# A change to a kernel

A Trainium2 kernel in Tile. Each change is traced through the code before it is run; then its result is given, and at the end why.

## The reference

~~~python
import numpy as np
import jax
import jax.numpy as jnp
def _softmax(x, axis=-1):
    return jax.nn.softmax(x, axis=axis)
def _gelu(x):
    return jax.nn.gelu(x, approximate=True)
def _silu(x):
    return jax.nn.silu(x)
def _sigmoid(x):
    return jax.nn.sigmoid(x)
def _layernorm(x, axis=-1, eps=1e-05):
    m = jnp.mean(x, axis=axis, keepdims=True)
    v = jnp.var(x, axis=axis, keepdims=True)
    return (x - m) / jnp.sqrt(v + eps)
def _scatter_add(tgt, idx, src, axis=0):
    return tgt.at[idx].add(src)
def _segment_sum(src, seg, n):
    return jax.ops.segment_sum(src, seg, n)
kernel_name = 'mk_macaron_d1_jaxref_r4_e671de'
def setup_inputs(seed: int=0):
    np.random.seed(seed)
    _w = jnp.asarray
    def _L0_attn_setup():
        import jax, jax.numpy as jnp
        import numpy as np
        EMB, HEADS = (256, 16)
        S = EMB // HEADS
        key = jax.random.key(seed)
        ks = jax.random.split(key, 7)
        b, t = (2, 512)
        sc = 0.02
        return {'x': jax.random.normal(ks[0], (b, t, EMB), jnp.float32), 'W_down': jax.random.normal(ks[1], (EMB, EMB), jnp.float32) * sc, 'tokeys': jax.random.normal(ks[2], (HEADS, S, S), jnp.float32) * sc, 'toqueries': jax.random.normal(ks[3], (HEADS, S, S), jnp.float32) * sc, 'tovalues': jax.random.normal(ks[4], (HEADS, S, S), jnp.float32) * sc, 'W_unify': jax.random.normal(ks[5], (EMB, EMB), jnp.float32) * sc, 'b_unify': jax.random.normal(ks[6], (EMB,), jnp.float32) * sc}
    _L0_attn_in = _L0_attn_setup()
    def _L0_ffn_setup():
        import jax, jax.numpy as jnp
        import numpy as np
        E = 8
        C = 320
        D = 256
        H = 1024
        B, S = (4, 512)
        key = jax.random.key(seed)
        ks = jax.random.split(key, 12)
        sc = 0.02
        return {'input': jax.random.normal(ks[0], (B, S, D), jnp.float32), 'router_w': jax.random.normal(ks[1], (D, E), jnp.float32) * sc, 'router_b': jnp.zeros((E,), jnp.float32), 'w1': jax.random.normal(ks[2], (E, D, H), jnp.float32) * sc, 'b1': jnp.zeros((E, H), jnp.float32), 'w2': jax.random.normal(ks[3], (E, H, D), jnp.float32) * sc, 'b2': jnp.zeros((E, D), jnp.float32), 'ow1': jax.random.normal(ks[4], (D, H), jnp.float32) * sc, 'ob1': jnp.zeros((H,), jnp.float32), 'ow2': jax.random.normal(ks[5], (H, D), jnp.float32) * sc, 'ob2': jnp.zeros((D,), jnp.float32)}
    _L0_ffn_in = _L0_ffn_setup()
    _d = {'L0_attn_x': _L0_attn_in['x'], 'L0_attn_W_down': _L0_attn_in['W_down'], 'L0_attn_tokeys': _L0_attn_in['tokeys'], 'L0_attn_toqueries': _L0_attn_in['toqueries'], 'L0_attn_tovalues': _L0_attn_in['tovalues'], 'L0_attn_W_unify': _L0_attn_in['W_unify'], 'L0_attn_b_unify': _L0_attn_in['b_unify'], 'L0_ffn_router_w': _L0_ffn_in['router_w'], 'L0_ffn_router_b': _L0_ffn_in['router_b'], 'L0_ffn_w1': _L0_ffn_in['w1'], 'L0_ffn_b1': _L0_ffn_in['b1'], 'L0_ffn_w2': _L0_ffn_in['w2'], 'L0_ffn_b2': _L0_ffn_in['b2'], 'L0_ffn_ow1': _L0_ffn_in['ow1'], 'L0_ffn_ob1': _L0_ffn_in['ob1'], 'L0_ffn_ow2': _L0_ffn_in['ow2'], 'L0_ffn_ob2': _L0_ffn_in['ob2']}
    _x0 = _d['L0_attn_x']
    _d['L0_attn_x'] = jax.random.normal(jax.random.fold_in(jax.random.key(seed), 1), (8, 1024, 256), dtype=_x0.dtype)
    del _x0
    return _d
def reference(L0_attn_x, L0_attn_W_down, L0_attn_tokeys, L0_attn_toqueries, L0_attn_tovalues, L0_attn_W_unify, L0_attn_b_unify, L0_ffn_router_w, L0_ffn_router_b, L0_ffn_w1, L0_ffn_b1, L0_ffn_w2, L0_ffn_b2, L0_ffn_ow1, L0_ffn_ob1, L0_ffn_ow2, L0_ffn_ob2):
    def _L0_attn_ref(x, W_down, tokeys, toqueries, tovalues, W_unify, b_unify):
        import jax, jax.numpy as jnp
        import numpy as np
        EMB, HEADS = (256, 16)
        S = EMB // HEADS
        b, t, e = x.shape
        h, s = (HEADS, S)
        scale = s ** (-0.25)
        xd = (x @ W_down).reshape(b, t, h, s)
        keys = jnp.einsum('bthk,hik->bthi', xd, tokeys) * scale
        queries = jnp.einsum('bthk,hik->bthi', xd, toqueries) * scale
        values = jnp.einsum('bthk,hik->bthi', xd, tovalues)
        dot = jnp.einsum('bqhs,bkhs->bhqk', queries, keys)
        attn = jax.nn.softmax(dot, axis=-1)
        out = jnp.einsum('bhqk,bkhs->bqhs', attn, values).reshape(b, t, e)
        return out @ W_unify + b_unify
    def _L0_ffn_ref(input, router_w, router_b, w1, b1, w2, b2, ow1, ob1, ow2, ob2):
        import jax, jax.numpy as jnp
        import numpy as np
        E = 8
        C = 320
        D = 256
        H = 1024
        B, S = (4, 512)
        Bq, Sq, Dq = input.shape
        N = Bq * Sq
        xf = input.reshape(N, Dq)
        probs = jax.nn.softmax(xf @ router_w + router_b, axis=-1)
        eid = jnp.argmax(probs, axis=-1)
        onehot = jax.nn.one_hot(eid, E, dtype=xf.dtype)
        rank = (jnp.cumsum(onehot, axis=0)[jnp.arange(N), eid] - 1.0).astype(jnp.int32)
        valid = rank < C
        pos = jnp.where(valid, rank, 0)
        vmask = valid.astype(xf.dtype)[:, None]
        buf = jnp.zeros((E, C, Dq), xf.dtype).at[eid, pos].add(xf * vmask)
        h = jax.nn.relu(jnp.einsum('ecd,edh->ech', buf, w1) + b1[:, None, :])
        y = jnp.einsum('ech,ehd->ecd', h, w2) + b2[:, None, :]
        y_tok = y[eid, pos] * vmask
        yov = jax.nn.relu(xf @ ow1 + ob1) @ ow2 + ob2
        out = y_tok + yov * (1.0 - vmask)
        return out.reshape(Bq, Sq, Dq)
    x = L0_attn_x
    x = x + 0.5 * _L0_ffn_ref(_layernorm(x, axis=-1), L0_ffn_router_w, L0_ffn_router_b, L0_ffn_w1, L0_ffn_b1, L0_ffn_w2, L0_ffn_b2, L0_ffn_ow1, L0_ffn_ob1, L0_ffn_ow2, L0_ffn_ob2)
    x = x + _L0_attn_ref(_layernorm(x, axis=-1), L0_attn_W_down, L0_attn_tokeys, L0_attn_toqueries, L0_attn_tovalues, L0_attn_W_unify, L0_attn_b_unify)
    x = x + 0.5 * _L0_ffn_ref(_layernorm(x, axis=-1), L0_ffn_router_w, L0_ffn_router_b, L0_ffn_w1, L0_ffn_b1, L0_ffn_w2, L0_ffn_b2, L0_ffn_ow1, L0_ffn_ob1, L0_ffn_ow2, L0_ffn_ob2)
    return x
_drawn_inputs = setup_inputs
def setup_inputs(seed=0):
    import zlib
    import numpy as np
    out = dict(_drawn_inputs(seed))
    spreads = {'L0_ffn_router_b': (0.0, 0.1),
     'L0_ffn_b1': (0.0, 0.285),
     'L0_ffn_b2': (0.0, 0.1),
     'L0_ffn_ob1': (0.0, 0.1),
     'L0_ffn_ob2': (0.0, 0.1)}
    factors = {'L0_attn_W_down': 8.0,
     'L0_attn_tokeys': 8.0,
     'L0_attn_toqueries': 8.0,
     'L0_attn_tovalues': 8.0,
     'L0_attn_W_unify': 8.0,
     'L0_attn_b_unify': 7.205}
    for name, (base, spread) in spreads.items():
        noise = np.random.default_rng([zlib.crc32(name.encode()), seed]).standard_normal(out[name].shape)
        drawn = base * np.exp(spread * noise) if base else spread * noise
        out[name] = jnp.asarray(drawn.astype(out[name].dtype))
    for name, factor in factors.items():
        out[name] = (out[name] * factor).astype(out[name].dtype)
    return out
~~~

## The kernel

This version passes the check below. Parts that the changes do not touch are left out, as marked.

~~~python
from contextlib import ExitStack, contextmanager
import concourse.bass as bass
import concourse.tile as tile
from concourse import mybir
from concourse._compat import with_exitstack
from concourse.ap import dram_disjoint_views
# ... lines 7 to 12 stand in the diff
P = 128
B, T, D = 8, 1024, 256
N = B * T
NT = N // P
TB = T // P
KC = D // P
E, CAP, H = 8, 320, 1024
MC = H // P
SLOTS = E * CAP
HEADS, S = 16, 16
G = HEADS // 4
EPS = 1e-5
@with_exitstack
def macaron(
    ctx: ExitStack, tc, x_in, w_down, bdq, bdk, bdv, wu, b_unify,
    router_w, router_b, w1, b1t, w2, b2, ow1, ob1t, ow2, ob2, out,
):
    nc = tc.nc
    PSUM, DRAM = bass.MemoryType.PSUM, bass.MemoryType.DRAM
    const = ctx.enter_context(tc.tile_pool(name="const", bufs=1))
    dram = ctx.enter_context(tc.tile_pool(name="dram", bufs=1, space=DRAM))
    psum = {}
    def big(name):
        return psum["big"].tile([P, 1024], F32, tag="big", name=name)
    def acc(name):
        return psum["acc"].tile([P, 512], F32, tag="acc", name=name)
    @contextmanager
    def two_sizes(name):
        with tc.tile_pool(
            name=f"{name}_big", bufs=3, space=PSUM, reuse_waits="tile"
        ) as psum["big"], tc.tile_pool(
            name=f"{name}_acc", bufs=2, space=PSUM, reuse_waits="tile"
        ) as psum["acc"]:
            yield
    xs = []
    for b in range(B):
        xb = const.tile([P, TB, D], F32, tag=f"x{b}", name=f"x{b}")
        nc.sync.dma_start(
            out=xb, in_=x_in[b].rearrange("(t p) d -> p t d", p=P)
        )
        xs.append(xb)
    def xt(t):
        return xs[t // TB][:, t % TB, :]
    def load(name, src, shape, pool=const):
        t = pool.tile(shape, F32, tag=name, name=name)
        nc.scalar.dma_start(out=t, in_=src)
        return t
    rw_sb = load("rw", router_w.rearrange("(k p) e -> p k e", p=P), [P, KC, E])
    rb_sb = load("rb", router_b.partition_broadcast(P), [P, E])
    b1_sb = load("b1", b1t, [P, E * MC])
    ob1_sb = load("ob1", ob1t, [P, MC])
    ob2_sb = load("ob2", ob2.partition_broadcast(P), [P, D])
    ident = const.tile([P, P], F32, tag="ident", name="ident")
    make_identity(nc, ident)
    ones = const.tile([P, P], F32, tag="ones", name="ones")
    nc.gpsimd.memset(ones, 1.0)
    before = const.tile([P, P], F32, tag="before", name="before")
    nc.gpsimd.affine_select(
# ... lines 71 to 78 stand in the diff
        nc.gpsimd.memset(desc[:, e : e + 1], float(E - e))
        nc.gpsimd.memset(first[:, e : e + 1], float(e * CAP))
    zero = const.tile([P, D], F32, tag="zero", name="zero")
    nc.gpsimd.memset(zero, 0.0)
    bufs, ys = [], []
    for f in range(2):
        buf = dram.tile([SLOTS, D], F32, tag=f"buf{f}", name=f"buf{f}")
        y = dram.tile([SLOTS + 1, D], F32, tag=f"y{f}", name=f"y{f}")
        nc.sync.dma_start(
            out=buf.rearrange("(r p) d -> p r d", p=P),
            in_=zero.unsqueeze(1).to_broadcast([P, SLOTS // P, D]),
        )
        nc.sync.dma_start(out=y[SLOTS : SLOTS + 1, :], in_=zero[0:1, :])
        bufs.append(buf)
        ys.append(y)
    small = ctx.enter_context(tc.tile_pool(name="small", bufs=3))
    def norm_stats(name, b, mean, rstd):
        st = small.tile([P, TB, 6], F32, tag="st", name=f"st_{name}")
        mv = small.tile([P, TB, 2], F32, tag="mv", name=f"mv_{name}")
        for t in range(TB):
            nc.vector.bn_stats(st[:, t, :], xs[b][:, t, :])
            nc.vector.bn_aggr(mv[:, t, :], st[:, t, :])
        nc.vector.tensor_copy(mean, mv[:, :, 0])
        v = small.tile([P, TB], F32, tag="v", name=f"v_{name}")
        nc.vector.tensor_scalar(v, mv[:, :, 1], EPS, None, ALU.add)
        half = small.tile([P, TB], I32, tag="half", name=f"half_{name}")
        nc.vector.tensor_single_scalar(
            half, v.bitcast(I32), 1, ALU.logical_shift_right
        )
        yi = small.tile([P, TB], I32, tag="yi", name=f"yi_{name}")
        nc.vector.tensor_scalar(
            yi, half, -1.0, float(0x5F3759DF), ALU.mult, ALU.add
        )
        y = yi.bitcast(F32)
        for i in range(4):
            a = small.tile([P, TB], F32, tag="a", name=f"a_{name}_{i}")
            nc.vector.tensor_tensor(a, y, y, ALU.mult)
            nc.vector.scalar_tensor_tensor(a, a, -0.5, v, ALU.mult, ALU.mult)
            to = rstd if i == 3 else small.tile(
                [P, TB], F32, tag="yn", name=f"yn_{name}_{i}"
# ... lines 119 to 127 stand in the diff
        ps = big(f"pt_{name}").rearrange("p (k c) -> p k c", k=KC)
        at = 0
        for r, n in rows:
            for k in range(KC):
                nc.tensor.transpose(
                    ps[:, k, at : at + n], r[:n, k * P : (k + 1) * P], ident[:n, :n]
                )
            at += n
        to = pool.tile([P, KC, width], F32, tag=tag, name=name)
        nc.scalar.copy(to, ps[:, :, :width])
        return to
    class Layer:
        def __init__(self, f):
            self.f = f
            def kept(name, shape, dtype=F32):
                return const.tile(shape, dtype, tag=f"{name}{f}", name=f"{name}{f}")
            self.mean = kept("mean", [P, NT])
            self.rstd = kept("rstd", [P, NT])
            self.logits = const.tile([P, NT, E], F32, tag="logits", name=f"logits{f}")
            self.slot = kept("slot", [P, NT], I32)
            self.over = kept("over", [P, NT])
        def of(self, t):
            return self.mean[:, t : t + 1], self.rstd[:, t : t + 1]
        def route(self, pool, b):
            sl = slice(b * TB, (b + 1) * TB)
            norm_stats(f"f{self.f}_{b}", b, self.mean[:, sl], self.rstd[:, sl])
            pl = acc(f"pl_{self.f}_{b}")
            for q in range(TB // 4):
                ts = range(b * TB + 4 * q, b * TB + 4 * q + 4)
                xnt = transposed(
                    pool, "xnt", f"rT_{self.f}_{b}_{q}",
                    [(normed(pool, "xn", f"rn_{self.f}_{t}", t, *self.of(t)), P) for t in ts],
                )
                for i in range(4):
                    at = (4 * q + i) * E
                    for k in range(KC):
                        nc.tensor.matmul(
                            pl[:, at : at + E],
                            lhsT=xnt[:, k, i * P : (i + 1) * P],
                            rhs=rw_sb[:, k, :],
                            start=(k == 0),
                            stop=(k == KC - 1),
                        )
            nc.vector.tensor_tensor(
                self.logits[:, sl, :],
                pl[:, : TB * E].rearrange("p (t e) -> p t e", e=E),
                rb_sb.unsqueeze(1).to_broadcast([P, TB, E]),
                ALU.add,
            )
        def assign(self, pool):
            f = self.f
            def wide(name):
                return pool.tile([P, NT, E], F32, tag="wide", name=f"{name}{f}")
            def one(name):
                return pool.tile([P, NT], F32, tag="one", name=f"{name}{f}")
            def over_e(a):
                return a.unsqueeze(2).to_broadcast([P, NT, E])
            def over_t(a):
                return a.unsqueeze(1).to_broadcast([P, NT, E])
            top = one("top")
            nc.vector.tensor_reduce(top, self.logits, AX.X, ALU.max)
            hot = wide("hot")
            nc.vector.tensor_tensor(hot, self.logits, over_e(top), ALU.is_equal)
            nc.vector.tensor_tensor(hot, hot, over_t(desc), ALU.mult)
            best = one("best")
            nc.vector.tensor_reduce(best, hot, AX.X, ALU.max)
# ... lines 194 to 198 left out
            nc.tensor.matmul(total, lhsT=ones, rhs=flat, start=True, stop=True)
# ... lines 200 to 206 left out
            while step < NT:
                nxt = wide(f"run{step}_")
                nc.vector.tensor_copy(nxt[:, :step, :], run[:, :step, :])
                nc.vector.tensor_tensor(
                    nxt[:, step:, :], run[:, step:, :], run[:, : NT - step, :], ALU.add
# ... lines 212 to 214 left out
            nc.vector.tensor_tensor(
                place, run, inside.rearrange("p (t e) -> p t e", e=E), ALU.add
            )
            nc.vector.tensor_tensor(place, place, hot, ALU.mult)
            rank = one("rank")
            nc.vector.tensor_reduce(rank, place, AX.X, ALU.add)
            nc.vector.tensor_tensor(hot, hot, over_t(first), ALU.mult)
            row = one("row")
            nc.vector.tensor_reduce(row, hot, AX.X, ALU.add)
            nc.vector.tensor_tensor(row, row, rank, ALU.add)
            valid = one("valid")
            nc.vector.tensor_scalar(valid, rank, float(CAP), None, ALU.is_lt)
            nc.vector.scalar_tensor_tensor(
                row, row, -float(SLOTS), valid, ALU.add, ALU.mult
            )
            nc.vector.tensor_scalar(self.slot, row, float(SLOTS), None, ALU.add)
            nc.vector.tensor_scalar(self.over, valid, -0.5, 0.5, ALU.mult, ALU.add)
        def at(self, t):
            return bass.IndirectOffsetOnAxis(ap=self.slot[:, t : t + 1], axis=0)
        def dispatch(self, pool):
            views = dram_disjoint_views(bufs[self.f], NT)
            for t in range(NT):
                xn = normed(pool, "send", f"send_{self.f}_{t}", t, *self.of(t))
                nc.gpsimd.indirect_dma_start(
                    out=views[t], out_offset=self.at(t), in_=xn, in_offset=None,
                    bounds_check=SLOTS - 1, oob_is_err=False,
                )
        def hidden(self, pool, tag, name, wa, xnt, width, bias):
            hs = []
            for m in range(0, MC, 2):
                ps = big(f"ph_{name}_{m}")
                for i in range(2):
                    for k in range(KC):
                        nc.tensor.matmul(
                            ps[:, i * 512 : i * 512 + width],
                            lhsT=wa[:, k, (m + i) * P : (m + i + 1) * P],
                            rhs=xnt[:, k, :],
                            start=(k == 0),
                            stop=(k == KC - 1),
                        )
                h = pool.tile([P, 2, width], F32, tag=tag, name=f"h_{name}_{m}")
                nc.scalar.activation(
                    h[:, 0, :], ps[:, :width], AF.Relu, bias=bias[:, m : m + 1]
                )
                nc.vector.tensor_scalar(
                    h[:, 1, :], ps[:, 512 : 512 + width], bias[:, m + 1 : m + 2], 0.0,
                    ALU.add, ALU.max,
# ... lines 262 to 264 left out
        def expert(self, pool, e):
            name = f"{self.f}_{e}"
            wa = pool.tile([P, KC, H], F32, tag="wa", name=f"wa_{name}")
            wb = pool.tile([P, MC, D], F32, tag="wb", name=f"wb_{name}")
            nc.sync.dma_start(out=wa, in_=w1[e].rearrange("(k p) f -> p k f", p=P))
            nc.sync.dma_start(out=wb, in_=w2[e].rearrange("(m p) d -> p m d", p=P))
            bb = pool.tile([P, D], F32, tag="bb", name=f"bb_{name}")
            nc.sync.dma_start(out=bb, in_=b2[e].partition_broadcast(P))
            nc.gpsimd.tensor_scalar(bb, bb, 0.5, None, ALU.mult)
            rows = []
            for c in range(0, CAP, P):
                n = min(P, CAP - c)
                r = pool.tile([P, D], F32, tag="rows", name=f"rows_{name}_{c}")
                nc.sync.dma_start(
                    out=r[:n, :], in_=bufs[self.f][e * CAP + c : e * CAP + c + n, :]
                )
                rows.append((r, n))
            xnt = transposed(pool, "xet", f"eT_{name}", rows)
            hs = self.hidden(
                pool, "he", f"e{name}", wa, xnt, CAP, b1_sb[:, e * MC : (e + 1) * MC]
            )
            for c in range(0, CAP, P):
                n = min(P, CAP - c)
                ps = acc(f"pe_{name}_{c}")
                for m in range(MC):
                    nc.tensor.matmul(
                        ps[:n, :D], lhsT=hs[m][:, c : c + n], rhs=wb[:, m, :],
                        start=(m == 0), stop=(m == MC - 1),
                    )
                y = pool.tile([P, D], F32, tag="y", name=f"y_{name}_{c}")
                nc.vector.scalar_tensor_tensor(
                    y[:n, :], ps[:n, :D], 0.5, bb[:n, :], ALU.mult, ALU.add
# ... lines 297 to 300 left out
        def overflow(self, pool, q, wa, wb, store):
            f = self.f
            ts = range(4 * q, 4 * q + 4)
            xnt = transposed(
                pool, "xnt", f"oT_{f}_{q}",
                [(normed(pool, "xn", f"on_{f}_{t}", t, *self.of(t)), P) for t in ts],
            )
            hs = self.hidden(pool, "ho", f"o{f}_{q}", wa, xnt, 4 * P, ob1_sb)
            for i in range(0, 4, 2):
                ps = acc(f"po_{f}_{q}_{i}")
                for j in range(2):
                    for m in range(MC):
                        nc.tensor.matmul(
                            ps[:, j * D : (j + 1) * D],
# ... lines 315 to 317 left out
                            stop=(m == MC - 1),
                        )
                o = pool.tile([P, 2, D], F32, tag="o", name=f"o_{f}_{q}_{i}")
                nc.vector.tensor_tensor(
                    o, ps.rearrange("p (t d) -> p t d", d=D),
                    ob2_sb.unsqueeze(1).to_broadcast([P, 2, D]), ALU.add,
                )
                back = pool.tile([P, 2, D], F32, tag="back", name=f"back_{f}_{q}_{i}")
                for j in range(2):
                    t = 4 * q + i + j
                    nc.vector.scalar_tensor_tensor(
                        xt(t), o[:, j, :], self.over[:, t : t + 1], xt(t),
                        ALU.mult, ALU.add,
                    )
                    nc.gpsimd.indirect_dma_start(
                        out=back[:, j, :], out_offset=None, in_=ys[f],
                        in_offset=self.at(t), bounds_check=SLOTS, oob_is_err=True,
                    )
                t = 4 * q + i
                two = xs[t // TB][:, t % TB : t % TB + 2, :]
                nc.vector.tensor_tensor(two, two, back, ALU.add)
                if store:
                    nc.sync.dma_start(
                        out=out[t // TB].rearrange("(t p) d -> p t d", p=P)[
                            :, t % TB : t % TB + 2, :
                        ],
                        in_=two,
                    )
        def feed_forward(self, store, routed):
            with two_sizes(f"ps{self.f}"), tc.tile_pool(
                name=f"ffn{self.f}", bufs=2, reuse_waits="tile"
            ) as pool, tc.tile_pool(
                name=f"ffn{self.f}m", bufs=4, reuse_waits="tile"
            ) as many, tc.tile_pool(
                name=f"ffn{self.f}o", bufs=1, reuse_waits="tile"
            ) as once:
                oa = once.tile([P, KC, H], F32, tag="oa", name=f"oa{self.f}")
                nc.sync.dma_start(out=oa, in_=ow1.rearrange("(k p) f -> p k f", p=P))
                ob = once.tile([P, MC, D], F32, tag="ob", name=f"ob{self.f}")
                nc.sync.dma_start(out=ob, in_=ow2.rearrange("(m p) d -> p m d", p=P))
                class Pools:
                    where = {"xn": many, "send": many, "rows": many, "he": many, "wide": many,
                             "one": many, "y": many, "back": many}
                    sizes = {"ho": 6, "he": 5, "wide": 3, "one": 8, "back": 3, "xn": 5, "rows": 3}
                    def tile(self, shape, dtype, tag, name):
                        at = self.where.get(tag, pool)
                        return at.tile(shape, dtype, tag=tag, name=name, bufs=self.sizes.get(tag))
                pools = Pools()
                if not routed:
                    for b in range(B):
                        self.route(pools, b)
                self.assign(pools)
                self.dispatch(pools)
                for e in range(E):
                    self.expert(pools, e)
                for q in range(NT // 4):
                    self.overflow(pools, q, oa, ob, store)
    def attention_weights(pool):
        wu_sb = pool.tile([P, G // 2, D], F32, tag="wu", name="wu")
        for r in range(0, P, 2 * S):
            for i in range(2):
# ... lines 379 to 397 stand in the diff
            nc.gpsimd.memset(vp, 1.0)
# ... lines 399 to 413 stand in the diff
                ps = bank(f"pt{name}_{b}_{q}_{k}")
                for i, r in enumerate(rows):
                    nc.tensor.transpose(
                        ps[:, i * P : (i + 1) * P], r[:, k * P : (k + 1) * P], ident
                    )
                nc.scalar.copy(to[:, k, :], ps)
                yield to
        def prepare(b):
            mean = small.tile([P, TB], F32, tag="amean", name=f"amean{b}")
# ... lines 423 to 450 stand in the diff
                    for m in range(KC):
                        nc.tensor.matmul(
                            ps[:, i * D + m * P : i * D + (m + 1) * P],
                            lhsT=xd[:, m, (t + i) * P : (t + i + 1) * P],
                            rhs=bdv_sb[:, m, :],
                            start=True,
                            stop=True,
                        )
                nc.scalar.copy(
                    vps[b % 2][:, : TB * HEADS * V].rearrange(
                        "p (t h s) -> p t h s", h=HEADS, s=V
                    )[:, t : t + 2, :, :S],
                    ps.rearrange("p (t h s) -> p t h s", h=HEADS, s=S),
                )
# ... lines 465 to 528 stand in the diff
            b, g = divmod(n, G)
            q, c = divmod(u, TB)
            if c == 0:
                avs[n, q] = av_pool.tile([P, 512], F32, tag="av", name=f"av_{n}_{q}")
            for h, ex in enumerate(exs):
                at = (c * HEADS + 4 * g + h) * V
                nc.tensor.matmul(
                    avs[n, q][32 * h : 32 * h + 32, :],
                    lhsT=vps[b % 2][:, at : at + 2 * S],
                    rhs=ex,
                    start=(c == 0),
                    stop=(c == TB - 1),
                )
            if c == TB - 1:
                divide(n, q)
        def divide(n, q):
            b, g = divmod(n, G)
            turned = pool.tile([P, 512], F32, tag="turned", name=f"turned_{n}_{q}")
            nc.vector.transpose(out=turned, in_=avs[n, q])
            by = turned.rearrange("p (j r) -> p j r", r=32)
            rec = pool.tile([P, 16], F32, tag="rec", name=f"rec_{n}_{q}")
            nc.vector.reciprocal(rec, by[:, :, S])
# ... lines 551 to 557 stand in the diff
            if g % 2 == 1:
                o = outs[b, g // 2, q] = pool.tile([P, 512], F32, tag="ho", name=f"ho_{n}_{q}")
# ... lines 560 to 566 stand in the diff
                        nc.tensor.matmul(
                            ps[:, i * D : (i + 1) * D],
                            lhsT=outs[b, g, q][:, at : at + P],
                            rhs=wu_sb[:, g, :],
                            start=(g == 0),
                            stop=(g == G // 2 - 1),
                        )
                two = xs[b][:, t : t + 2, :]
                nc.vector.tensor_tensor(
                    two, two, ps.rearrange("p (t d) -> p t d", d=D), ALU.add
                )
                yield
        def route(b):
            sl = slice(b * TB, (b + 1) * TB)
            mean, rstd = router.mean[:, sl], router.rstd[:, sl]
            norm_stats(f"f1_{b}", b, mean, rstd)
            yield
# ... lines 584 to 590 stand in the diff
                            pl[:, i * E : (i + 1) * E],
                            lhsT=xnt[:, k, i * P : (i + 1) * P],
                            rhs=rw_sb[:, k, :],
                            start=(k == 0),
                            stop=(k == KC - 1),
                        )
                nc.vector.tensor_tensor(
                    router.logits[:, b * TB + 4 * q : b * TB + 4 * q + 4, :],
                    pl[:, : 4 * E].rearrange("p (t e) -> p t e", e=E),
                    rb_sb.unsqueeze(1).to_broadcast([P, 4, E]),
                    ALU.add,
                )
                yield
        beside = []
        def step():
            while beside:
                first = min(beside, key=lambda work: work[0])
                if next(first[1], StopIteration) is not StopIteration:
                    return
                beside.remove(first)
        def done_by(n):
            while any(by <= n for by, _ in beside):
                step()
        def queue(n):
            b, g = divmod(n, G)
            if n + 2 < PAIRS:
                beside.append((n, project(n + 2)))
            if g == 0:
                if b > 0:
                    beside.append((n, unify(b - 1)))
                if b + 1 < B:
                    beside.append((n + 1, prepare(b + 1)))
            if g == 1 and b > 0:
                beside.append((n + 3, route(b - 1)))
        for work in (prepare(0), project(0), project(1)):
# ... lines 626 to 632 stand in the diff
        lower(0, 0)
        last = None
        for n in range(PAIRS):
# ... lines 636 to 651 stand in the diff
                if u == TB + 1 and ahead:
                    lower(n + 1, 0)
                elif u >= 2:
                    step()
            if ahead:
                lowest(n + 1, 1)
            done_by(n)
        weigh(*last)
        for work in (unify(B - 1), route(B - 1)):
            for _ in work:
                pass
    layers = [Layer(0), Layer(1)]
    layers[0].feed_forward(store=False, routed=False)
# ... lines 665 to 680 stand in the diff
    import numpy as _np
    import concourse.bacc as _bacc
    import concourse.tile as _tile
    from concourse import mybir as _mybir
    from concourse.bass_utils import run_bass_kernel_spmd as _run
    a = {k.split("_", 2)[2]: _np.ascontiguousarray(v) for k, v in inputs.items()}
    def blocks(w, groups, apart):
        to = _np.zeros((P, groups, P), w.dtype)
        per = HEADS // groups
        for h in range(HEADS):
            r, c = (h % 8) * S, (h % per) * apart
            to[r : r + S, h // per, c : c + S] = w[h].T
        return to
    wu = _np.zeros((P, G, D), a["W_unify"].dtype)
    for h in range(HEADS):
        r = (h % 4) * 32
        wu[r : r + S, h // 4, :] = a["W_unify"][h * S : (h + 1) * S, :]
    arrays = {
        "x": a["x"],
        "w_down": a["W_down"],
        "bdq": blocks(a["toqueries"], G, 32),
        "bdk": blocks(a["tokeys"], G, 32),
        "bdv": blocks(a["tovalues"], KC, S),
        "wu": wu,
        "b_unify": a["b_unify"],
        "router_w": a["router_w"],
        "router_b": a["router_b"],
        "w1": a["w1"],
        "b1t": _np.ascontiguousarray(a["b1"].reshape(E * MC, P).T),
        "w2": a["w2"],
        "b2": a["b2"],
        "ow1": a["ow1"],
        "ob1t": _np.ascontiguousarray(a["ob1"].reshape(MC, P).T),
        "ow2": a["ow2"],
        "ob2": a["ob2"],
    }
    nc = _bacc.Bacc("TRN2", target_bir_lowering=False, num_devices=1)
    args, feed = [], {}
    for name, v in arrays.items():
        feed[f"in_{name}_dram"] = v
        args.append(
            nc.dram_tensor(
                f"in_{name}_dram", v.shape, _mybir.dt.from_np(v.dtype), kind="ExternalInput"
            ).ap()
        )
    for i, (shape, dtype) in enumerate(_OUTS):
        dt = _mybir.dt.from_np(_np.dtype(dtype))
        args.append(nc.dram_tensor(f"out_{i}_dram", shape, dt, kind="ExternalOutput").ap())
    with _tile.TileContext(nc) as tc:
        macaron(tc, *args)
    r = _run(nc, [feed], core_ids=[0])
    got = tuple(r.results[0][f"out_{i}_dram"] for i in range(len(_OUTS)))
    return got[0]
~~~

## The check

Each version is built for the chip and then run in the instruction-level simulator with its race detector on. The run must end, and the outputs must be finite and agree with the reference within bounds. A version can fail by a data race, a semaphore race, a deadlock, NaN or inf, wrong values, a read of memory that it has not written, or a refusal by the build. The simulator fills memory that was never written with NaN and refuses most reads of bytes that still belong to an earlier tile. Tile gives a tile its slot at its first write; tiles of one tag take their slots in the order in which the code first writes them, while other ready work may be reordered; a deadlock over slots is found when the kernel is built. The race detector takes semaphore waits and drains, with what follows from them, as order. Queue order serves between TensorE's matmuls and transposes, except in the row-tile case below; on another engine it does not order a compute instruction's write after an earlier compute instruction's read, whatever the distance. It also counts as data races, when nothing orders them, two engines on one PSUM bank and 32-partition quadrant, reads included; two matmuls from different row tiles of one tiling mode into one bank and quadrant; and two Pool instructions in which different Q7 cores both read or both write the same 16 partitions, the cores being counted from each operand's start partition. A wait on an engine's compute instruction covers its earlier compute instructions. Most reads of SBUF or PSUM bytes last written under another tensor's name are refused, padding included.

## Change 1, to the kernel above

~~~diff
--- before.py
+++ after.py
@@ -7,6 +7,7 @@
 from concourse.masks import make_identity
 F32 = mybir.dt.float32
 I32 = mybir.dt.int32
+F32R = mybir.dt.float32r
 AF = mybir.ActivationFunctionType
 ALU = mybir.AluOpType
 AX = mybir.AxisListType
@@ -71,8 +72,14 @@
         out=before, in_=ones, compare_op=ALU.is_gt, fill=0.0, base=0,
         pattern=[[1, P]], channel_multiplier=-1,
     )
-    kbias = const.tile([P, 1], F32, tag="kbias", name="kbias")
-    nc.vector.tensor_reduce(kbias, ident[:, 16:P:32], AX.X, ALU.add)
+    second = const.tile([P, 1], F32, tag="second", name="second")
+    nc.vector.tensor_reduce(
+        second, ident.rearrange("p (h r) -> p h r", r=2 * S)[:, :, S:], AX.XY, ALU.add
+    )
+    sign = const.tile([P, 1], F32, tag="sign", name="sign")
+    nc.vector.tensor_scalar(sign, second, -2.0, 1.0, ALU.mult, ALU.add)
+    ones_r = const.tile([P, P], F32R, tag="ones_r", name="ones_r")
+    nc.vector.tensor_copy(ones_r, ones)
     desc = const.tile([P, E], F32, tag="desc", name="desc")
     first = const.tile([P, E], F32, tag="first", name="first")
     for e in range(E):
@@ -119,9 +126,9 @@
             )
             nc.vector.scalar_tensor_tensor(to, a, 1.5, y, ALU.add, ALU.mult)
             y = to
-    def normed(pool, tag, name, t, mean, rstd):
+    def normed(pool, tag, name, t, mean, rstd, on=None):
         xn = pool.tile([P, D], F32, tag=tag, name=name)
-        nc.vector.tensor_scalar(xn, xt(t), mean, rstd, ALU.subtract, ALU.mult)
+        (on or nc.vector).tensor_scalar(xn, xt(t), mean, rstd, ALU.subtract, ALU.mult)
         return xn
     def transposed(pool, tag, name, rows):
         width = sum(n for _, n in rows)
@@ -379,19 +386,26 @@
                 nc.scalar.dma_start(
                     out=wu_sb[r + i * S : r + (i + 1) * S, :, :], in_=wu[r : r + S, i::2, :]
                 )
+        both = []
+        for name, bd in (("bdq", bdq), ("bdk", bdk)):
+            t = load(name, bd, [P, G, P], pool)
+            two = t.rearrange("p g (h r) -> p (g h) r", r=2 * S)
+            nc.vector.tensor_copy(two[:, :, S:], two[:, :, :S])
+            both.append(t)
         return (
             load("wd", w_down.rearrange("(k p) m -> p k m", p=P), [P, KC, D], pool),
-            load("bdq", bdq, [P, G, P], pool),
-            load("bdk", bdk, [P, G, P], pool),
+            *both,
             load("bdv", bdv, [P, KC, P], pool),
             wu_sb,
             load("bu", b_unify.partition_broadcast(P), [P, D], pool),
         )
-    def attention(pool, kept, one, av_pool, weights, router):
+    def attention(pool, kept, sc_pool, pm_pool, av_pool, weights, router):
         wd_sb, bdq_sb, bdk_sb, bdv_sb, wu_sb, bu_sb = weights
         PAIRS, UNITS = B * G, 2 * TB
         def bank(name):
-            return one.tile([P, 512], F32, tag="ps", name=name)
+            return sc_pool.tile([P, 512], F32, tag="sc", name=name)
+        def bank_v(name):
+            return pm_pool.tile([P, 512], F32, tag="pm", name=name)
         vps, V = [], S + 1
         for i in range(2):
             vp = kept.tile([P, TB * HEADS * V + S], F32, tag=f"vp{i}", name=f"vp{i}")
@@ -399,15 +413,15 @@
             vps.append(vp)
         lows = []
         for i in range(2):
-            low = kept.tile([P, TB, P], F32, tag=f"low{i}", name=f"low{i}")
+            low = kept.tile([P, 4, P], F32, tag=f"low{i}", name=f"low{i}")
             nc.gpsimd.memset(low, 0.0)
             lows.append(low)
-        xds, qts, kts, halves, outs_t, outs = {}, {}, {}, {}, {}, {}
+        xds, qts, kts, mts, halves, outs_t, outs = {}, {}, {}, {}, {}, {}, {}
         def rows_transposed(name, b, q, mean, rstd):
             rows = []
             for t in range(4 * q, 4 * q + 4):
                 rows.append(
-                    normed(pool, "xn", f"{name}_{b}_{t}", b * TB + t, mean[:, t : t + 1], rstd[:, t : t + 1])
+                    normed(pool, "xn", f"{name}_{b}_{t}", b * TB + t, mean[:, t : t + 1], rstd[:, t : t + 1], nc.gpsimd)
                 )
             to = pool.tile([P, KC, 512], F32, tag="xnt", name=f"T{name}_{b}_{q}")
             for k in range(KC):
@@ -423,28 +437,25 @@
             rstd = small.tile([P, TB], F32, tag="arstd", name=f"arstd{b}")
             norm_stats(f"a{b}", b, mean, rstd)
             yield
-            xnts = []
+            xd = xds[b] = pool.tile([P, KC, T], F32, tag="xd", name=f"xd{b}")
             for q in range(2):
                 for xnt in rows_transposed("an", b, q, mean, rstd):
                     yield
-                xnts.append(xnt)
-            nc.gpsimd.tensor_tensor(
-                xs[b], xs[b], bu_sb.unsqueeze(1).to_broadcast([P, TB, D]), ALU.add
-            )
-            xd = xds[b] = pool.tile([P, KC, T], F32, tag="xd", name=f"xd{b}")
-            for q in range(2):
                 for m in range(KC):
                     ps = bank(f"pxd_{b}_{m}_{q}")
                     for k in range(KC):
                         nc.tensor.matmul(
                             ps,
                             lhsT=wd_sb[:, k, m * P : (m + 1) * P],
-                            rhs=xnts[q][:, k, :],
+                            rhs=xnt[:, k, :],
                             start=(k == 0),
                             stop=(k == KC - 1),
                         )
                     nc.scalar.copy(xd[:, m, q * 512 : (q + 1) * 512], ps)
                     yield
+            nc.gpsimd.tensor_tensor(
+                xs[b], xs[b], bu_sb.unsqueeze(1).to_broadcast([P, TB, D]), ALU.add
+            )
             for t in range(0, TB, 2):
                 ps = bank(f"pv_{b}_{t}")
                 for i in range(2):
@@ -465,64 +476,86 @@
                 yield
         def project(n):
             b, g = divmod(n, G)
-            qt = qts[n] = pool.tile([P, T], F32, tag="q", name=f"q_{n}")
-            kt = kts[n] = pool.tile([P, T], F32, tag="k", name=f"k_{n}")
+            qt = qts[n] = pool.tile([P, T], F32R, tag="q", name=f"q_{n}")
+            kt = kts[n] = pool.tile([P, 2, T], F32R, tag="k", name=f"k_{n}")
             for q in range(2):
-                for to, bd, what in ((kt, bdk_sb, "k"), (qt, bdq_sb, "q")):
+                sl = slice(q * 512, (q + 1) * 512)
+                for bd, what in ((bdk_sb, "k"), (bdq_sb, "q")):
                     ps = bank(f"p{what}_{n}_{q}")
-                    sl = slice(q * 512, (q + 1) * 512)
                     nc.tensor.matmul(
                         ps, lhsT=bd[:, g, :], rhs=xds[b][:, g // 2, sl], start=True, stop=True
                     )
-                    if what == "q":
-                        nc.scalar.copy(to[:, sl], ps)
+                    whole = pool.tile([P, 512], F32, tag="whole", name=f"w{what}_{n}_{q}")
+                    nc.scalar.copy(whole, ps)
+                    if what == "k":
+                        high = kt[:, 0, sl]
+                        nc.gpsimd.tensor_copy(high, whole)
+                        nc.gpsimd.tensor_tensor(
+                            kt[:, 1, sl], whole, high.bitcast(F32), ALU.subtract
+                        )
                     else:
-                        nc.scalar.activation(to[:, sl], ps, AF.Identity, bias=kbias)
+                        high = pool.tile([P, 512], F32R, tag="high", name=f"high_{n}_{q}")
+                        nc.gpsimd.tensor_scalar(high, whole, sign, None, ALU.mult)
+                        nc.gpsimd.tensor_scalar(whole, whole, second, None, ALU.mult)
+                        nc.gpsimd.tensor_tensor(qt[:, sl], whole, high.bitcast(F32), ALU.add)
                     yield
-        def maxima(n, u, heads):
-            t, q = divmod(u, 2)
-            if n not in halves:
-                halves[n] = pool.tile([P, TB, 2, 4], F32, tag="halves", name=f"halves_{n}")
-            for h in heads:
-                r = 32 * h
-                ps = bank(f"pm_{n}_{u}_{h}")
-                nc.tensor.matmul(
-                    ps,
-                    lhsT=qts[n][r : r + S, t * P : (t + 1) * P],
-                    rhs=kts[n][r : r + S, q * 512 : (q + 1) * 512],
-                    start=True,
-                    stop=True,
-                )
-                nc.vector.tensor_reduce(
-                    halves[n][:, t, q, h : h + 1], ps, AX.X, ALU.max, negate=True
-                )
         def lowest(n, q):
             ts = slice(4 * q, 4 * q + 4)
+            low = pool.tile([P, 4, 4], F32, tag="lowest", name=f"lowest_{n}_{q}")
             nc.vector.tensor_tensor(
-                lows[n % 2][:, ts, S:P:32], halves[n][:, ts, 0, :], halves[n][:, ts, 1, :], ALU.min
+                low, halves[n][:, ts, 0, :], halves[n][:, ts, 1, :], ALU.min
+            )
+            high = pool.tile([P, 4, 4], F32R, tag="lowhigh", name=f"lowhigh_{n}_{q}")
+            nc.gpsimd.tensor_copy(high, low)
+            to = lows[q]
+            nc.gpsimd.tensor_copy(to[:, :, 0 : P : 2 * S], high.bitcast(F32))
+            nc.gpsimd.tensor_tensor(
+                to[:, :, 1 : P : 2 * S], low, high.bitcast(F32), ALU.subtract
             )
         def lower(n, q):
+            m = mts[n, q] = pool.tile([P, 512], F32R, tag="m", name=f"m_{n}_{q}")
             ps = bank(f"plow_{n}_{q}")
             for i in range(4):
-                nc.tensor.transpose(ps[:, i * P : (i + 1) * P], lows[n % 2][:, 4 * q + i, :], ident)
-            half = qts[n][:, q * 512 : (q + 1) * 512]
-            nc.vector.tensor_tensor(half, half, ps, ALU.add)
-        def scores(n, u, heads):
+                nc.tensor.transpose(ps[:, i * P : (i + 1) * P], lows[q][:, i, :], ident)
+            nc.scalar.copy(m, ps)
+        def row_group(n, heads, m, mheads, u):
             q, c = divmod(u, TB)
+            t, half = divmod(u, 2)
+            qs, ks = slice(q * 512, (q + 1) * 512), slice(c * P, (c + 1) * P)
+            qm, km = slice(t * P, (t + 1) * P), slice(half * 512, (half + 1) * 512)
+            todo = []
+            for h in heads:
+                r = slice(32 * h, 32 * h + 32)
+                ps = bank(f"psc_{n}_{u}_{h}")
+                todo.append((ps, [
+                    (kts[n][r, 0, ks], qts[n][r, qs]),
+                    (kts[n][r, 1, ks], qts[n][r, qs]),
+                    (ones_r[r, :], mts[n, q][r, :]),
+                ]))
+            if m is not None:
+                if m not in halves:
+                    halves[m] = pool.tile([P, TB, 2, 4], F32, tag="halves", name=f"halves_{m}")
+                for h in mheads:
+                    r = slice(32 * h, 32 * h + 32)
+                    ps = bank_v(f"pm_{m}_{u}_{h}")
+                    todo.append((ps, [(qts[m][r, qm], kts[m][r, i, km]) for i in range(2)]))
+            for i in range(3):
+                for ps, passes in todo:
+                    if i < len(passes):
+                        nc.tensor.matmul(
+                            ps, lhsT=passes[i][0], rhs=passes[i][1],
+                            start=(i == 0), stop=(i == len(passes) - 1),
+                        )
             exs = []
-            for h in heads:
-                r = 32 * h
-                ps = bank(f"psc_{n}_{u}_{h}")
-                nc.tensor.matmul(
-                    ps,
-                    lhsT=kts[n][r : r + S + 1, c * P : (c + 1) * P],
-                    rhs=qts[n][r : r + S + 1, q * 512 : (q + 1) * 512],
-                    start=True,
-                    stop=True,
-                )
+            for h, (ps, _) in zip(heads, todo):
                 ex = pool.tile([P, 512], F32, tag="ex", name=f"ex_{n}_{u}_{h}")
                 nc.scalar.activation(ex, ps, AF.Exp, scale=S ** -0.5)
                 exs.append(ex)
+            if m is not None:
+                for h, (ps, _) in zip(mheads, todo[len(heads) :]):
+                    nc.vector.tensor_reduce(
+                        halves[m][:, t, half, h : h + 1], ps, AX.X, ALU.max, negate=True
+                    )
             return exs
         avs = {}
         def weigh(n, u, exs):
@@ -551,7 +584,7 @@
             if g % 2 == 0:
                 outs_t[q] = pool.tile([P, 16, 32], F32, tag=f"ot{q}", name=f"ot_{n}_{q}")
             at = S * (g % 2)
-            nc.vector.tensor_tensor(
+            nc.gpsimd.tensor_tensor(
                 outs_t[q][:, :, at : at + S], by[:, :, :S],
                 rec.unsqueeze(2).to_broadcast([P, 16, S]), ALU.mult,
             )
@@ -560,7 +593,7 @@
                 nc.vector.transpose(out=o, in_=outs_t[q].rearrange("p j r -> p (j r)"))
         def unify(b):
             for t in range(0, TB, 2):
-                ps = bank(f"pu_{b}_{t}")
+                ps = bank_v(f"pu_{b}_{t}")
                 for i in range(2):
                     q, at = divmod((t + i) * P, 512)
                     for g in range(G // 2):
@@ -584,7 +617,7 @@
             for q in range(2):
                 for xnt in rows_transposed("rn", b, q, mean, rstd):
                     yield
-                pl = bank(f"pl_{b}_{q}")
+                pl = bank_v(f"pl_{b}_{q}")
                 for i in range(4):
                     for k in range(KC):
                         nc.tensor.matmul(
@@ -626,7 +659,8 @@
             for _ in work:
                 pass
         for u in range(UNITS):
-            maxima(0, u, range(4))
+            row_group(0, (), 0, (0, 1), u)
+            row_group(0, (), 0, (2, 3), u)
             if u == TB - 1:
                 lowest(0, 0)
         lowest(0, 1)
@@ -636,16 +670,13 @@
             ahead = n + 1 < PAIRS
             queue(n)
             for u in range(UNITS):
-                exs = scores(n, u, (0, 1))
-                if ahead:
-                    maxima(n + 1, u, (2, 3))
+                other = n + 1 if ahead else None
+                exs = row_group(n, (0, 1), other, (2, 3), u)
                 if last is not None:
                     weigh(*last)
-                exs += scores(n, u, (2, 3))
-                if ahead:
-                    maxima(n + 1, u, (0, 1))
-                    if u == TB - 1:
-                        lowest(n + 1, 0)
+                exs += row_group(n, (2, 3), other, (0, 1), u)
+                if ahead and u == TB - 1:
+                    lowest(n + 1, 0)
                 last = (n, u, exs)
                 if u == 1:
                     lower(n, 1)
@@ -665,16 +696,18 @@
     with tc.tile_pool(name="attn", bufs=2, reuse_waits="tile") as pool, tc.tile_pool(
         name="attn_w", bufs=1, reuse_waits="tile"
     ) as once, tc.tile_pool(
-        name="ps_one", bufs=7, space=PSUM, reuse_waits="tile"
-    ) as one, tc.tile_pool(name="ps_av", bufs=1, space=PSUM, reuse_waits="tile") as av_pool:
+        name="ps_sc", bufs=4, space=PSUM, reuse_waits="tile"
+    ) as sc_pool, tc.tile_pool(
+        name="ps_pm", bufs=3, space=PSUM, reuse_waits="tile"
+    ) as pm_pool, tc.tile_pool(name="ps_av", bufs=1, space=PSUM, reuse_waits="tile") as av_pool:
         class Pools:
-            sizes = {"ho": 4, "ex": 10, "xn": 5, "q": 3, "k": 3, "ot0": 1, "ot1": 1, "turned": 1}
+            sizes = {"ho": 4, "ex": 8, "xn": 4, "xnt": 1, "q": 3, "k": 3, "ot0": 1, "ot1": 1, "turned": 1, "high": 1}
             def tile(self, shape, dtype, tag, name):
                 return pool.tile(shape, dtype, tag=tag, name=name, bufs=self.sizes.get(tag))
         weights = attention_weights(once)
         ordered = {mybir.EngineType.PE, mybir.EngineType.Activation, mybir.EngineType.DVE}
         with tc.manual_schedule(engines=ordered):
-            attention(Pools(), once, one, av_pool, weights, layers[1])
+            attention(Pools(), once, sc_pool, pm_pool, av_pool, weights, layers[1])
     layers[1].feed_forward(store=True, routed=True)
 _OUTS = [((B, T, D), "float32")]
 def kernel(**inputs):
~~~

### Trace

1. Hunks in order.
- `F32R` is named.
- `kbias` gives way to `second`, `sign` (`[P, 1]`) and `ones_r` (`[P, P]` F32R), all written by VectorE.
- `normed` takes an engine `on`.
- `bdq`/`bdk` get each head's 16 columns copied into the next 16.
- PSUM tags become "sc" (`bank`) and "pm" (`bank_v`).
- `low{i}` shrinks to `[P, 4, P]`, indexed by `q`.
- `rows_transposed` normalises on GpSimd.
- `prepare` uses each `xnt` at once; the `bu_sb` add moves after the loop.
- `project` writes F32R `qt` `[P, T]` and `kt` `[P, 2, T]` through new tags "whole" and "high" on GpSimd.
- `lowest` adds tags "lowest", "lowhigh"; `lower` writes F32R tag "m".
- `row_group` replaces `scores` and `maxima`.
- The multiply in `divide` moves to GpSimd; `unify` and `route` use "pm".
- Pools: "sc" 4, "pm" 3, "av" 1; "ex" 8, "xn" 4, "xnt" 1, "high" 1.

2. Constants. Row p of `ident` viewed `[4, 32]`, columns 16..31 of each block, sums to 1 when p % 32 ≥ 16. So `second` is 0 on rows 0-15 and 1 on rows 16-31 of each head; `sign` is +1 and −1. `blocks(..., G, 32)` puts head h at columns (h % 4)·32..+16; the copy fills +16..+32 from a disjoint source.

3. Arithmetic. Rows 0-15 of `qt`: `high` = r(q), `whole`·0 = 0, sum r(q). Rows 16-31: q − r(q). `kt[:, 0]` = r(k) and `kt[:, 1]` = k − r(k) on both halves. Two passes over 32 rows give (qh + ql)·(kh + kl) = q·k. If F32R does not round, the low parts are 0. The max pass swaps operands and yields the same product. `negate=True` then `ALU.min` gives −max; columns 32h and 32h+1 of `lows[q]` take its two parts, the rest stay 0 from `memset(low, 0.0)`. After the transpose these are rows 32h, 32h+1 of `m`, and `ones_r[r, :]` sums them into every key row. The value is right, and scale 0.25 equals (16^−0.25)².

4. Legality. `whole`, `high`, `low`, `by`, `rec`, `xt(t)` are all SBUF, so no GpSimd operand touches PSUM. `mean`, `rstd`, `sign`, `second` are fp32 pointer scalars starting at partition 0. All new GpSimd operands span 128 partitions from 0, so each core keeps its own 16. Both operands of each new matmul are F32R and start at partition 32h. On GpSimd writing float32r the Trainium skill does not say.

5. Accumulation and banks. 4 + 3 + 1 = 8 banks. A group holds heads (0,1) for scores and (2,3) for maxima, four row tiles, each `ps` its own tile. Each tile is written from one row slice `r` only, with `start=(i == 0)` on its first pass; interleaved groups sit in different banks, so no start clears another's bits.

6. PSUM slots under `manual_schedule` (PE, ACT, DVE in code order). A group takes two "sc" and two "pm" tiles. Their readers, `activation` and `tensor_reduce`, follow in the same call. The next group's second "pm" tile reuses a slot whose reduce is already issued. `route`'s `pl` and `unify`'s `ps` are read before their `yield`. These rotations close.

7. "ex" with 8 slots. Unit u writes 2, `weigh(*last)` reads the previous 4, then 2 more: at most 6 live.

8. "m" with 2 slots. Order: `lower(0,0)`, `lower(0,1)` at u=1, `lower(1,0)` at u=9, `lower(1,1)` at n=1, u=1. m(0,0) is last read at u=7, before u=9; m(0,1) at u=15, before n=1, u=1. `lows[0]` is rewritten at u=7 of n, after its transpose at u=9 of n−1; `lows[1]` at the end of n, after `lower(n, 1)` at u=1. Both are written before their transposes. "halves": n+2 is first written at n+1, u=0, after `lowest(n, 1)`.

9. "q"/"k" with 3 slots: `project(n + 2)` runs during n and takes the slot of n−1, whose last matmul was in n−1. "xd" with 2 slots: `prepare(1)` replaces nothing; `prepare(2)` at n=4 replaces xd0, last read by `project(3)` at n=1.

10. Can two generators meet on tag "xnt", now one slot? `rows_transposed` writes `to[:, k, :]` and does `yield to` per k; the readers are the matmuls issued later by `prepare` or `route`. `step` picks the lowest deadline. `prepare(b + 1)` has deadline n+1 from g=0 and ends by `done_by` at g=1. `route(b - 1)` is queued at g=1 with deadline n+3, first at n=5 with deadline 8.

11. Yield counts. `prepare`: 1 + 2·(2+2) + 4 = 13, plus one call to finish. `project` and `unify`: 4 each. `route`: 1 + 2·(2+1) = 7, on the printed lines. While `ahead` holds, `step()` runs at u=2..15 except u=9: 13 calls per n. A finished generator is removed inside the same call.

12. n=4: `project(6)` 4, `unify(0)` 4, `prepare(2)` 5 (stats, k0, k1, m0, m1). n=5: the list is prepare (5), `project(7)` (5), `route(0)` (8); `min` keeps the first. Prepare takes 8, project 4, and the 13th call gives route its first yield, `norm_stats`. `done_by(5)` finds nothing left.

13. n=6: `project(8)` has deadline 6 and takes 4 calls. Route needs 6 more: k0, k1, `pl`, twice. It ends at the 11th call. So route is finished before n=7, and no "xnt" tile is left unread when `prepare(3)` starts at n=8. The pattern repeats with period 4; at n=28 there is no prepare, and `route(7)` runs alone at the end. In `prepare`, q=1's copy into `to` follows q=0's matmuls in code order, so the single slot is free of cycles.

14. "xn" with 4 slots: four rows live until k=1's transposes; the next four come after. "whole" is 2 slots and "high" 1, each read within the step. GpSimd is outside the ordered set and may reorder. The moved `bu_sb` add writes `xs[b]` after the GpSimd reads in `normed`; Tile tracks that write-after-read and all normalisations in `prepare` precede it in code.

15. SBUF per partition, bytes. Const: xs 65536, rw 64, rb 32, b1 256, ob1 32, ob2 1024, ident/ones/before/ones_r 2048, second/sign 64, desc/first 64, zero 1024, logits 2048, kept 2048: 74240. Small ×3: st 192, mv 64, v, half, yi, a, yn, amean, arstd 32 each: 1440. attn_w: wu, bdq, bdk, wd 8192, bdv, bu 2048, vp 2×8768, low 4096: 31872. attn: xn 4096, xnt 4096, xd 16384, q 12288, k 24576, whole 4096, high 2048, lowest/lowhigh 256, m 4096, halves 512, ex 16384, turned 2048, rec 128, ot 4096, ho 8192: 103296. Total 210848 against about 208 KiB = 212992, as the Trainium skill's page "SBUF — State Buffer" gives it. It fits by about 2,000 bytes.

16. Weighing. No race, slot cycle or stale read follows from the printed lines. The riskiest new access is the single-slot `xnt`, closed by the step counts and by `nc.scalar.copy(xd[...], ps)` and its matmuls standing inside the q loop. What remains open is a build refusal: F32R outputs from GpSimd, F32R accumulation, and a 2 KiB space margin. A pass is the forecast.

Verdict before the run: it passes the check (chance of passing: 60 in 100).

### Result

The version passed the check. It also gave the right result on a Trainium2 chip.

## Why change 1 passed

A near version gave wrong values:

~~~text
output 0 (8, 1024, 256): relative error 2.782e-01 (under 2e-2 is asked for); farthest at (6, 605, 12): -4.1415510177612305 for -0.15789425373077393
~~~

From that version to this one:

~~~diff
--- before.py
+++ after.py
@@ -438,7 +438,4 @@
             norm_stats(f"a{b}", b, mean, rstd)
             yield
-            nc.gpsimd.tensor_tensor(
-                xs[b], xs[b], bu_sb.unsqueeze(1).to_broadcast([P, TB, D]), ALU.add
-            )
             xd = xds[b] = pool.tile([P, KC, T], F32, tag="xd", name=f"xd{b}")
             for q in range(2):
@@ -457,4 +454,7 @@
                     nc.scalar.copy(xd[:, m, q * 512 : (q + 1) * 512], ps)
                     yield
+            nc.gpsimd.tensor_tensor(
+                xs[b], xs[b], bu_sb.unsqueeze(1).to_broadcast([P, TB, D]), ALU.add
+            )
             for t in range(0, TB, 2):
                 ps = bank(f"pv_{b}_{t}")
~~~

The place that decides the values is the position of the bias add in `prepare`. The reference computes `x + _L0_attn_ref(_layernorm(x, axis=-1), ...)`, so `b_unify` joins the residual only and must not reach the normalised input. The kernel adds `bu_sb` into `xs[b]` in place, while `normed` reads `xt(t)`, a view of the same `xs[b]`. Tile draws its dependencies from the order in the code: a write placed before a read is seen by that read.

In the passing version the add stands after the `for q in range(2):` loop. All 8 `normed` reads of batch b, 4 per `q`, come first, and the add is a write after those reads. The rule comes from the code and the reference.

In the near version the add stands between `norm_stats(f"a{b}", b, mean, rstd)` and that loop. `mean` and `rstd` belong to x, but `normed` forms (x + `b_unify` − mean)·rstd. The shifted rows go through `wd_sb` into `xd`, and from there into queries, keys and values of every batch. The accesses stay ordered and finite, so the run ends with wrong values: relative error 2.782e-01 against 2e-2. The message names no instruction; the moved add is the only difference. The same error on a chip: not run.

The trace in hindsight. The forecast was right. Step 14 decided it: every `normed` read in `prepare` precedes the `bu_sb` add in code, the order that the near version breaks. Step 16 ranked `xnt` above it.

The sums of step 15 stand: 74240 + 1440 + 31872 + 103296 = 210848.

The result settles the open doubts: GpSimd F32R outputs, F32R matmuls and the SBUF total all built, and the chip run was right. The counts of steps 11 to 13 follow from printed lines; step 15 assumed a 32-byte padding for the smallest tiles and used an approximate limit.

To carry over. When an in-place add into a residual buffer is moved inside a Tile kernel, list every read of that buffer that needs the old value, here the statistics and each `normed` call in `prepare`, and check that all of them stand before the add in code order.
